# A change to a kernel

A Trainium2 kernel in raw Bass. Each change is traced through the code before it is run; then its result is given, and at the end why.

## The inputs

The reference program's inputs, by name, type and shape:

~~~text
L0_attn_x: float32 [8, 256, 128]
L0_attn_Wqkv: float32 [128, 384]
L0_attn_bqkv: float32 [384]
L0_attn_Wout: float32 [128, 128]
L0_attn_bout: float32 [128]
L0_ffn_gate_w: float32 [128, 16]
L0_ffn_gate_b: float32 [16]
L0_ffn_shared_wg: float32 [128, 64]
L0_ffn_shared_wu: float32 [128, 64]
L0_ffn_shared_wd: float32 [64, 128]
L0_ffn_experts_wg: float32 [16, 128, 64]
L0_ffn_experts_wu: float32 [16, 128, 64]
L0_ffn_experts_wd: float32 [16, 64, 128]
~~~

## The kernel

This version passes the check below. Parts that the changes do not touch are left out, as marked.

~~~python
import numpy as np
import concourse.bass as bass
from concourse import mybir
from contextlib import ExitStack
B, T, C, H, D = 8, 256, 128, 16, 8
E, I, TOPK = 16, 64, 2
P = 128
GB = 2
G = B // GB
GT = GB * T
NTB = GT // P
SB = T // P
NQ = 4
QB = H // NQ
NBLK = B * QB
LEAD = 4
NCH = E // 2 + 1
NCHUNKS = G * NCH
PRODUCTS = ((0, 0), (1, 0), (2, 0), (0, 1), (1, 1), (0, 2))
RUNS = (((0, 3, 0), (3, 2, 0), (5, 1, 0)), ((0, 3, 0), (3, 2, 1), (5, 1, 2)))
WRITES = sum(len(runs) for runs in RUNS)
TERMS = len(PRODUCTS)
PARTS = 3
KROWS = TERMS * D
MROW = 2 * KROWS
MROWS = 2 * PARTS
KALL = MROW + MROWS
SCALE = float(D) ** -0.5
EPS = 1e-5
CHLEAD = 6
FIRST, LAST = -CHLEAD, NBLK + 2
def late_a(blk):
    at = {("T1", b): 4 * b + 5 for b in range(B - 1)} | {("T1", B - 1): NBLK}
    at |= {("O1", g): 8 * g + 10 for g in range(G - 1)} | {("O1", G - 1): NBLK + 1}
    at |= {("G4a", 0): FIRST}
    for g in range(1, G):
        at |= {("G1", g): 8 * g - 13, ("G2a", g): 8 * g - 12, ("G3a", g): 8 * g - 10, ("G4a", g): 8 * g - 8}
    found = [what for what, where in at.items() if where == blk]
    assert len(found) < 2
    return found
def early_b(blk):
    at = {("T2", b): 4 * b + 6 for b in range(B - 1)} | {("T2", B - 1): NBLK + 1}
    at |= {("O2", g): 8 * g + 11 for g in range(G - 1)} | {("O2", G - 1): NBLK + 2}
    at |= {("G5", 0): FIRST, ("G6", 0): FIRST + 1}
    for g in range(1, G):
        at |= {("G4b", g): 8 * g - 12, ("G2b", g): 8 * g - 11, ("G3b", g): 8 * g - 9, ("G5", g): 8 * g - 8,
               ("G6", g): 8 * g - 7}
    found = [what for what, where in at.items() if where == blk]
    assert len(found) < 2
    return found
def bank_uses():
    a = {("G1", 0): 0, ("G2a", 0): 1, ("G3a", 0): 2}
    b = {("G2b", 0): 0, ("G3b", 0): 1, ("G4b", 0): 2}
    s = {}
    for blk in range(FIRST, LAST + 1):
        n, q = blk + CHLEAD, blk + LEAD
        for what in early_b(blk):
            b[what] = len(b)
        if n < NCHUNKS:
            a["hg", n] = len(a)
            b["hu", n] = len(b)
        for what in late_a(blk):
            a[what] = len(a)
        for i in range(NQ):
            if 0 <= q < NBLK:
                s["max", q * NQ + i] = len(s)
            if i == 1 and blk % 2 == 0 and blk // 2 + 1 in range(2 * B):
                s["M", blk // 2 + 1] = len(s)
    return a, b, s
def layer_kernel(nc, x, wqk, wv, bias, wout, gate_w, gate_b, swg, swu, swd, ewg, ewu, ewd,
                 cos, sin, ident, identb, iota, kones, out):
    f32, f32r, bf16, u32 = mybir.dt.float32, mybir.dt.float32r, mybir.dt.bfloat16, mybir.dt.uint32
    ALU = mybir.AluOpType
    ACT = mybir.ActivationFunctionType
    AX = mybir.AxisListType
    A_USE, B_USE, S_USE = bank_uses()
    q_dram = nc.dram_tensor("q_parts", [B, 4, NQ, KROWS, T], bf16).ap()
    k_dram = nc.dram_tensor("k_parts", [B, 4, NQ, KROWS, T], bf16).ap()
    w_dram = nc.dram_tensor("route_w", [G, E, GT], f32).ap()
    ctx = ExitStack()
    with ctx:
        def sb(name, shape, dt=f32):
            return ctx.enter_context(nc.sbuf_tensor(name, shape, dt))
        def ps(name):
            return ctx.enter_context(nc.psum_tensor(name, [P, 512], f32))
        def sem(name):
            return ctx.enter_context(nc.semaphore(name))
# ... lines 88 to 107 left out
        xT_hi, xT_lo = sb("xT_hi", [P, 2, GT], f32r), sb("xT_lo", [P, 2, GT], f32r)
# ... lines 109 to 119 left out
        pv_sb = sb("pv_sb", [P, 2, T])
# ... lines 121 to 123 left out
        th = sb("th", [P, 2, GT])
        gu = sb("gu", [P, 2, GT])
        hid_hi, hid_lo = sb("hid_hi", [P, 2, GT], f32r), sb("hid_lo", [P, 2, GT], f32r)
# ... lines 127 to 130 left out
        top, topi = sb("top", [P, NTB, 8]), sb("topi", [P, NTB, 8], u32)
        topf = sb("topf", [P, NTB, TOPK])
        den2 = sb("den2", [P, NTB, 1])
        wsel = sb("wsel", [P, NTB, TOPK, E])
        wtok = sb("wtok", [P, NTB, E])
        wT = sb("wT", [NTB * E, P])
        wbc = sb("wbc", [P, 2, E // 2, GT])
        stage = wbc[:, 1].rearrange("p c t -> p (c t)")
# ... lines 139 to 142 left out
        PV, FA, FB, Y = ps("PV"), ps("FA"), ps("FB"), ps("Y")
# ... lines 144 to 150 left out
        xhi_ready, xlo_ready = sem("xhi_ready"), sem("xlo_ready")
# ... lines 152 to 155 left out
        md_ready = sem("md_ready")
        s1_ready, s1_read, s2_ready, exp_done = sem("s1_ready"), sem("s1_read"), sem("s2_ready"), sem("exp_done")
        pv_done, pv_copied = sem("pv_done"), sem("pv_copied")
        fa_ready, fa_read, fb_ready, fb_read = sem("fa_ready"), sem("fa_read"), sem("fb_ready"), sem("fb_read")
        th_ready, gu_weighted, hid_hi_ready, hid_ready = sem("th_ready"), sem("gu_weighted"), sem("hid_hi_ready"), sem("hid_ready")
        down_done, y_copied, z_ready, o_ready, out_done = sem("down_done"), sem("y_copied"), sem("z_ready"), sem("o_ready"), sem("out_done")
        wtok_ready, wd_done, wbc_ld = sem("wtok_ready"), sem("wd_done"), [sem("wbc_ld0"), sem("wbc_ld1")]
        dve_step, pool_step = sem("dve_step"), sem("pool_step")
        block = ctx.enter_context(nc.Block())
        def chunk_group(n):
            return n // NCH, n % NCH
        def chunk_cols(c):
            return (0, I) if c == 0 else (I + (c - 1) * P, I + c * P)
# ... lines 169 to 179 left out
        def _(sp):
# ... lines 181 to 202 left out
            def load_hats(h):
                b, half = h // 2, h % 2
                slot = b % 2
                sp.wait_ge(scratch_done[slot], 16 * WRITES * (b // GB + 1))
                if h < 4:
                    sp.wait_ge(hat_zeroed, 2)
                else:
                    sp.wait_ge(s2_ready, 2 * NQ * (h - 3))
                for r in range(2):
                    rows = slice(KROWS * r, KROWS * (r + 1))
                    pairs = slice(NQ * half, NQ * (half + 1))
                    for hat, dram in ((q_hat[rows, slot, pairs, :], q_dram), (k_hat[rows, slot, pairs, r, :], k_dram)):
                        sp.dma_start(hat, dram[b, 2 * half + r].rearrange("j k t -> k j t")).then_inc(hat_ld[h % 4], 16)
            def load_max(h):
                sp.wait_ge(s1_read, S_USE["M", h] + 1)
                if h >= 4:
                    sp.wait_ge(s2_ready, 2 * NQ * (h - 3))
                half = h % 2
                sp.dma_start(q_hat[MROW:KALL, (h // 2) % 2, NQ * half:NQ * (half + 1), :],
                             mT[0:MROWS * NQ, h % 2, :]).then_inc(max_ld[h % 4], 16)
            def load_route(g):
# ... lines 224 to 227 left out
                if g >= 2:
                    sp.wait_ge(gu_weighted, NCH * (g - 1))
                for e2 in range(2):
                    src = w_dram[g].rearrange("(c z) t -> z c t", z=2)[e2].unsqueeze(0)
                    sp.dma_start(wbc[I * e2:I * (e2 + 1), g % 2],
                                 src.broadcast_to([I, E // 2, GT])).then_inc(wbc_ld[g % 2], 16)
            scratch(0)
            load_hats(0)
# ... lines 236 to 238 left out
            load_hats(2)
            load_hats(3)
            for blk in range(FIRST, LAST + 1):
                if blk % 2 == 0 and blk // 2 + 1 in range(2 * B):
                    load_max(blk // 2 + 1)
                if blk % 2 == 0 and blk // 2 + 3 in range(4, 2 * B):
                    load_hats(blk // 2 + 3)
                for g in range(1, G):
                    if 8 * g - 8 == blk:
                        scratch(GB * g)
                    if 8 * g - 7 == blk:
# ... lines 250 to 260 left out
        def _(pe):
# ... lines 262 to 265 left out
            def take_a(key):
                if A_USE[key]:
                    pe.wait_ge(fa_read, A_USE[key])
            def take_b(key):
                if B_USE[key]:
                    pe.wait_ge(fb_read, B_USE[key])
# ... lines 272 to 349 left out
            def maxima_to_rows(h):
                pe.wait_ge(md_ready, h + 1)
                if h == 0:
                    pe.wait_ge(ld_idb, 16)
                bank = take_s(("M", h)).bitcast(bf16)
                for t in range(SB):
                    last = nc.tensor.transpose(bank[0:MROWS * NQ, t * P:(t + 1) * P],
                                               md[:, t].rearrange("p r x j -> p (r x j)"), identb_sb[:])
                last.then_inc(s1_ready, 1)
# ... lines 359 to 382 left out
            def attend(q):
                b, r, hg = q // QB, q % 2, (q // 2) % 2
                if q % QB == 0:
                    pe.wait_ge(fa_read, A_USE["G4a", b // GB] + 1)
                    if b:
                        pe.wait_ge(pv_copied, b)
                pe.wait_ge(exp_done, NQ * (q + 1))
                for s in range(SB):
                    for j in range(NQ):
                        last = nc.tensor.matmul(PV[32 * j:32 * j + 32, hg * T:(hg + 1) * T],
                                                vx[:, (b // GB) % 2, SB * (b % GB) + s, r, NQ * hg + j, :],
                                                probs[:, (q % 2) * NQ + j, s * T:(s + 1) * T],
                                                start=(r == 0 and s == 0), stop=(r == 1 and s == SB - 1))
                last.then_inc(pv_done, 1)
            def up(n, which):
                g, c = chunk_group(n)
                lo, hi = chunk_cols(c)
                if n == 0:
                    pe.wait_ge(up_split, 2)
                if c == 0:
                    pe.wait_ge(xlo_ready, g + 1)
                if which == "hg":
                    take_a(("hg", n))
                    bank, w_hi, w_lo, done = FA, wg_hi, wg_lo, fa_ready
                else:
                    take_b(("hu", n))
                    bank, w_hi, w_lo, done = FB, wu_hi, wu_lo, fb_ready
                split_product(bank[0:hi - lo, :], w_hi[:, lo:hi], w_lo[:, lo:hi],
                              xT_hi[:, g % 2], xT_lo[:, g % 2]).then_inc(done, 1)
            def down(n):
                g, c = chunk_group(n)
                rows = I if c == 0 else P
                pe.wait_ge(hid_ready, n + 1)
                if n == 0:
                    pe.wait_ge(down_split, 2)
                if c == 0 and g:
                    pe.wait_ge(y_copied, g)
                split_product(Y[:], wd_hi[0:rows, c, :], wd_lo[0:rows, c, :], hid_hi[0:rows, n % 2, :],
                              hid_lo[0:rows, n % 2, :], c == 0, c == NCH - 1).then_inc(down_done, 1)
            fill_a("G1", 0)
            for kind in ("G2", "G3"):
# ... lines 424 to 426 left out
            for blk in range(FIRST, LAST + 1):
# ... lines 428 to 430 left out
                for i in range(NQ):
                    if 0 <= blk < NBLK:
                        exp_scores(blk, i)
                    if 0 <= q < NBLK:
                        max_scores(q, i)
                    if i == 0:
                        for kind, g in early_b(blk):
                            fill_b(kind, g)
                        if 0 <= blk - 1 < NBLK:
                            attend(blk - 1)
                    if i == 1:
                        if blk % 2 == 0 and blk // 2 + 1 in range(2 * B):
                            maxima_to_rows(blk // 2 + 1)
                        if n < NCHUNKS:
                            up(n, "hu")
                    if i == 2:
                        for kind, g in late_a(blk):
                            fill_a(kind, g)
                if 0 <= n - 1 < NCHUNKS:
                    down(n - 1)
        @block.scalar
        def _(act):
            act.dma_start(wg_sb[:, 0:I], swg).then_inc(ld_up, 16)
# ... lines 454 to 456 left out
            act.dma_start(wd_sb[0:I, 0, :], swd).then_inc(ld_down, 16)
            act.dma_start(wd_sb[:, 1:NCH, :], ewd).then_inc(ld_down, 16)
            act.dma_start(identb_sb[:], identb).then_inc(ld_idb, 16)
            act.dma_start(iota_sb[:], iota).then_inc(ld_iota, 16)
# ... lines 461 to 464 left out
            def read_a(kind, g):
                gp = g % 2
                if kind == "G1":
                    act.wait_ge(fa_ready, A_USE[kind, g] + 1)
                    nc.scalar.activation(xT_hi[:, gp, :], FA[:], ACT.Copy).then_inc(xhi_ready, 1)
                    if g == 0:
                        act.wait_ge(xlo_ready, 1)
                    nc.scalar.activation(xT[:, gp, :], FA[:], ACT.Copy).then_inc(fa_read, 1)
                elif kind == "G4a":
                    act.wait_ge(fa_ready, A_USE[kind, g] + 1)
                    if g == 0:
                        act.wait_ge(vx_const, 1)
                    v = FA[:].rearrange("p (t a r d) -> p t a r d", t=NTB, r=2, d=D)
                    nc.scalar.activation(vx[:, gp, :, 0, :, 0:D], v[:, :, :, 0, :], ACT.Copy)
                    nc.scalar.activation(vx[:, gp, :, 1, :, 2 * D:3 * D], v[:, :, :, 1, :], ACT.Copy).then_inc(fa_read, 1)
                elif kind == "O1":
                    act.wait_ge(fa_ready, A_USE[kind, g] + 1)
                    if g:
                        act.wait_ge(o_ready, g)
                    nc.scalar.activation(zT[:], FA[:], ACT.Identity, bias=bias_sb[:, 5:6]).then_inc(fa_read, 1)
            def read_b(kind, g):
                if kind == "G4b":
                    if g == 0:
                        act.wait_ge(ld_gate, 16 * (1 + NTB))
                    act.wait_ge(fb_ready, B_USE[kind, g] + 1)
                    nc.scalar.activation(logitT[:], FB[:, 0:P], ACT.Identity,
                                         bias=gateb_sb[:, 0:1]).then_inc(fb_read, 1)
                elif kind == "G5":
                    act.wait_ge(fb_ready, B_USE[kind, g] + 1)
                    nc.scalar.activation(sig[:].rearrange("p t e -> p (t e)"), FB[:, 0:P], ACT.Exp,
                                         scale=-1.0).then_inc(fb_read, 1)
                elif kind == "G6":
                    act.wait_ge(fb_ready, B_USE[kind, g] + 1)
                    if g:
                        act.wait_ge(wd_done, 16 * g)
                    nc.scalar.activation(wT[:], FB[0:NTB * E, 0:P], ACT.Copy).then_inc(fb_read, 1)
                    act.wait_ge(fb_read, B_USE[kind, g] + 1)
                    act.dma_start(w_dram[g].rearrange("e (b t) -> b e t", t=P), wT[:]).then_inc(wd_done, 16)
                elif kind == "T2":
                    act.wait_ge(fb_ready, B_USE[kind, g] + 1)
                    nc.scalar.activation(attnT[:, (g % GB) * T:(g % GB + 1) * T], FB[:, 0:T], ACT.Identity,
                                         bias=bias_sb[:, 4:5]).then_inc(fb_read, 1)
                elif kind == "O2":
                    act.wait_ge(fb_ready, B_USE[kind, g] + 1)
                    nc.scalar.activation(zT[:], FB[:], ACT.Copy).then_inc(fb_read, 1)
# ... lines 510 to 514 left out
            act.wait_ge(ld_up, 64)
            nc.scalar.activation(wg_hi[:], wg_sb, ACT.Copy).then_inc(up_hi_ready, 1)
            nc.scalar.activation(wu_hi[:], wu_sb, ACT.Copy).then_inc(up_hi_ready, 1)
            act.wait_ge(stats_ready, 2)
            nc.scalar.activation(std[:, 1:], veps[:, 1:], ACT.Sqrt).then_inc(std_ready, 1)
            act.wait_ge(ld_down, 32)
            nc.scalar.activation(wd_hi[0:I, 0, :], wd_sb[0:I, 0, :], ACT.Copy)
            nc.scalar.activation(wd_hi[:, 1:, :], wd_sb[:, 1:, :], ACT.Copy).then_inc(down_hi_ready, 1)
            act.wait_ge(ld_bias, 16)
            read_b("G4b", 0)
            def exponentials(head):
                act.wait_ge(s2_ready, head + 1)
                if head >= 2 * NQ and head % NQ == 0:
                    act.wait_ge(pv_done, head // NQ - 1)
                nc.scalar.activation(probs[:, head % (2 * NQ), :], S2[head % 2][:], ACT.Exp,
                                     scale=SCALE).then_inc(exp_done, 1)
            for blk in range(FIRST, LAST + 1):
                n = blk + CHLEAD
                for i in range(NQ):
                    if 0 <= blk < NBLK:
                        exponentials(blk * NQ + i)
                    if i == 0:
                        if n < NCHUNKS:
                            rows = I if n % NCH == 0 else P
                            act.wait_ge(fa_ready, A_USE["hg", n] + 1)
                            if n >= 2:
                                act.wait_ge(fb_read, B_USE["hu", n - 2] + 1)
                            nc.scalar.activation(th[0:rows, n % 2, :], FA[0:rows, :], ACT.Tanh,
                                                 scale=0.5).then_inc(th_ready, 1)
                        for kind, g in early_b(blk):
                            read_b(kind, g)
                    if i == 1 and 0 <= n - 1 < NCHUNKS:
                        rows = I if (n - 1) % NCH == 0 else P
                        act.wait_ge(gu_weighted, n)
                        if n >= 3:
                            act.wait_ge(down_done, n - 2)
                        nc.scalar.activation(hid_hi[0:rows, (n - 1) % 2, :], gu[0:rows, (n - 1) % 2, :],
                                             ACT.Copy).then_inc(hid_hi_ready, 1)
                    if i == 1 and n - 2 >= 0 and n - 2 < NCHUNKS and (n - 2) % NCH == NCH - 1:
                        g = (n - 2) // NCH
                        act.wait_ge(down_done, NCH * (g + 1))
                        nc.scalar.activation(yT[:, g % 2, :], Y[:], ACT.Copy).then_inc(y_copied, 1)
                    if i == 1 and blk >= 1 and blk % QB == 0:
                        b = blk // QB - 1
                        act.wait_ge(pv_done, QB * (b + 1))
                        if b:
                            act.wait_ge(fa_ready, A_USE["T1", b - 1] + 1)
                        nc.scalar.activation(pv_sb[:].rearrange("p a t -> p (a t)"), PV[:], ACT.Copy).then_inc(pv_copied, 1)
                    if i == 2:
                        for kind, g in late_a(blk):
                            read_a(kind, g)
        @block.vector
        def _(dve):
            steps = [0]
            def after(instruction):
                steps[0] += 1
                instruction.then_inc(dve_step, 1)
                dve.wait_ge(dve_step, steps[0])
            def moments(gs):
                for g in gs:
                    dve.wait_ge(ld_x[g], 16)
                    for t in range(NTB):
                        last = nc.vector.bn_stats(stats[:, g, t, :], x_sb[:, g, t, :])
                after(last)
            def variances(gs):
# ... lines 580 to 583 left out
                nc.vector.tensor_scalar(veps[:, gs[0]:gs[-1] + 1], mv[:, gs[0]:gs[-1] + 1, :, 1], EPS, None,
                                        ALU.add).then_inc(stats_ready, 1)
            def inverse_std(gs, count):
                dve.wait_ge(std_ready, count)
                after(nc.vector.reciprocal(rstd[:, gs[0]:gs[-1] + 1], std[:, gs[0]:gs[-1] + 1]))
            def normalise(g):
                if g >= 2:
                    dve.wait_ge(resid_ready, g - 1)
                for t in range(NTB):
                    nc.vector.tensor_scalar(xn[:, g % 2, t, :], x_sb[:, g, t, :], mv[:, g, t, 0:1],
                                            rstd[:, g, t:t + 1], ALU.subtract, ALU.mult).then_inc(xn_ready, 1)
            def route(g, stage):
                s16, t2 = sig[:, :, 0:E], top[:, :, 0:TOPK]
                if stage == 0:
                    dve.wait_ge(fb_read, B_USE["G5", g] + 1)
                    after(nc.vector.tensor_scalar(s16, s16, 1.0, None, ALU.add))
                    after(nc.vector.reciprocal(s16, s16))
                    for t in range(NTB):
                        last = nc.vector.max(top[:, t, :], sig[:, t, 0:E])
                    after(last)
                elif stage == 1:
                    for t in range(NTB):
                        last = nc.vector.max_index(topi[:, t, :], top[:, t, :], sig[:, t, 0:E])
                    after(nc.vector.tensor_tensor(den2[:], top[:, :, 0:1], top[:, :, 1:2], ALU.add))
                    after(nc.vector.tensor_copy(topf[:], topi[:, :, 0:TOPK]))
                elif stage == 2:
                    after(nc.vector.reciprocal(den2[:], den2[:]))
                    if g == 0:
                        dve.wait_ge(ld_iota, 16)
                    after(nc.vector.tensor_tensor(
                        wsel[:], iota_sb[:].unsqueeze(1).unsqueeze(1).broadcast_to([P, NTB, TOPK, E]),
                        topf[:].unsqueeze(3).broadcast_to([P, NTB, TOPK, E]), ALU.is_equal))
                    after(nc.vector.tensor_tensor(wsel[:], wsel[:], t2.unsqueeze(3).broadcast_to([P, NTB, TOPK, E]),
                                                  ALU.mult))
                elif stage == 3:
                    after(nc.vector.tensor_tensor(wtok[:], wsel[:, :, 0, :], wsel[:, :, 1, :], ALU.add))
                    nc.vector.scalar_tensor_tensor(wtok[:], wtok[:], 0.5, den2[:].broadcast_to([P, NTB, E]),
                                                   ALU.mult, ALU.mult).then_inc(wtok_ready, 1)
            def negate_maxima(h):
                slot, half = (h // 2) % 2, h % 2
                dve.wait_ge(s1_read, S_USE["max", 2 * NQ * (h + 1) - 1] + 1)
                m = mx[:, slot, half].rearrange("p t r j -> p (t r) j")
                part = [md[:, :, :, k, :].rearrange("p t r j -> p (t r) j") for k in range(PARTS)]
                left = mrest[:].rearrange("p (a j) -> p a j", j=NQ)
                after(nc.vector.tensor_scalar(part[0], m, -1.0, None, ALU.mult))
                after(nc.vector.scalar_tensor_tensor(left, m, -1.0, part[0], ALU.mult, ALU.subtract))
                after(nc.vector.tensor_copy(part[1], left))
                nc.vector.tensor_tensor(part[2], left, part[1], ALU.subtract).then_inc(md_ready, 1)
            def maxima_to_rows(h):
                if h >= 2:
                    dve.wait_ge(max_ld[(h - 2) % 4], 16 * ((h - 2) // 4 + 1))
                use = S_USE["M", h]
                dve.wait_ge(s1_ready, use + 1)
                nc.vector.tensor_copy(mT[0:MROWS * NQ, h % 2, :],
                                      S1[use % 2].bitcast(bf16)[0:MROWS * NQ, 0:T]).then_inc(s1_read, 1)
            def read_a(kind, g):
                if kind in ("G2a", "G3a"):
                    w = 0 if kind == "G2a" else 1
                    if g:
                        dve.wait_ge(parts_done[1], 2 * g - 1 + w)
                    else:
                        dve.wait_ge(ld_rope, 32)
                        dve.wait_ge(ld_bias, 16)
                    dve.wait_ge(fa_ready, A_USE[kind, g] + 1)
                    nc.vector.scalar_tensor_tensor(rope[:, w, 0, :], FA[:], bias_sb[:, 2 * w:2 * w + 1], cos_sb[:],
                                                   ALU.add, ALU.mult).then_inc(fa_read, 1)
                elif kind == "T1":
                    dve.wait_ge(fa_ready, A_USE[kind, g] + 1)
                    both = FA[:].rearrange("p (u a k) -> p u a k", u=2 * SB, k=2 * D)
                    after(nc.vector.reciprocal(rden[:], both[:, :, :, D]))
                    if g:
                        dve.wait_ge(fb_ready, B_USE["T2", g - 1] + 1)
                    nc.vector.tensor_tensor(attn[:].rearrange("p t (u a d) -> p (t u) a d", u=2, d=D),
                                            both[:, :, :, 0:D],
                                            rden[:].unsqueeze(3).broadcast_to([P, 2 * SB, 2 * NQ, D]),
                                            ALU.mult).then_inc(fa_read, 1)
            def read_b(kind, g):
                if kind in ("G2b", "G3b"):
                    w = 0 if kind == "G2b" else 1
                    dve.wait_ge(fb_ready, B_USE[kind, g] + 1)
                    nc.vector.scalar_tensor_tensor(rope[:, w, 1, :], FB[:], bias_sb[:, 2 * w + 1:2 * w + 2], sin_sb[:],
                                                   ALU.add, ALU.mult).then_inc(fb_read, 1)
# ... lines 666 to 669 left out
            normalise(0)
            dve.wait_ge(wqk_hi_ready, 1)
            nc.vector.tensor_tensor(wqk_lo[:], wqk_sb[:], wqk_hi[:].bitcast(f32), ALU.subtract).then_inc(wqk_split, 1)
            moments([1, 2])
            dve.wait_ge(xhi_ready, 1)
            nc.vector.tensor_tensor(xT_lo[:, 0, :], FA[:], xT_hi[:, 0, :].bitcast(f32), ALU.subtract).then_inc(xlo_ready, 1)
            moments([3])
            for w, kind in enumerate(("G2", "G3")):
# ... lines 678 to 680 left out
                read_b(kind + "b", 0)
                dve.wait_ge(fa_read, A_USE[kind + "a", 0] + 1)
                dve.wait_ge(fb_read, B_USE[kind + "b", 0] + 1)
                split(nc.vector, dve, after, w, 0, 0)
            inverse_std(list(range(1, G)), 2)
            for blk in range(FIRST, LAST + 1):
                n, q = blk + CHLEAD, blk + LEAD
                for g in range(1, G):
                    if 8 * g - 13 == blk:
                        normalise(g)
                maxima = blk // 2 + 1 if blk % 2 == 0 and blk // 2 + 1 in range(2 * B) else None
                routed = [g for kind, g in early_b(blk) if kind == "G5"]
                if maxima is not None:
                    negate_maxima(maxima)
                for i in range(NQ):
                    if 0 <= q < NBLK:
                        use = S_USE["max", q * NQ + i]
                        dve.wait_ge(s1_ready, use + 1)
                        nc.vector.tensor_reduce(mx[:, (q // QB) % 2, (q // 2) % 2, :, q % 2, i],
                                                S1[use % 2][:].rearrange("p (t s) -> p t s", t=SB),
                                                axis=AX.X, op=ALU.max).then_inc(s1_read, 1)
                    if i == 0:
                        for kind, g in early_b(blk):
                            read_b(kind, g)
                    if n < NCHUNKS and i == 1:
                        rows = I if n % NCH == 0 else P
                        dve.wait_ge(th_ready, n + 1)
                        nc.vector.scalar_tensor_tensor(th[0:rows, n % 2, :], th[0:rows, n % 2, :], 1.0,
                                                       FA[0:rows, :], ALU.add, ALU.mult).then_inc(fa_read, 1)
                    if maxima is not None and i == 1:
                        maxima_to_rows(maxima)
                    if n < NCHUNKS and i == 2:
                        dve.wait_ge(fb_ready, B_USE["hu", n] + 1)
                        dve.wait_ge(fa_read, A_USE["hg", n] + 1)
                        if n >= 2:
                            dve.wait_ge(hid_ready, n - 1)
                        nc.vector.tensor_tensor(gu[0:rows, n % 2, :], FB[0:rows, :], th[0:rows, n % 2, :],
                                                ALU.mult).then_inc(fb_read, 1)
                    for g in routed:
                        route(g, i)
                for kind, g in late_a(blk):
                    read_a(kind, g)
        @block.gpsimd
        def _(pool):
            steps = [0]
            def after(instruction):
                steps[0] += 1
                instruction.then_inc(pool_step, 1)
                pool.wait_ge(pool_step, steps[0])
            nc.gpsimd.memset(gatew_sb[:], 0.0)
            nc.gpsimd.memset(gateb_sb[:], 0.0).then_inc(gate_zeroed, 1)
            nc.gpsimd.memset(k_hat[0:MROW, 1].rearrange("p a r t -> p (a r t)").bitcast(u32), 0).then_inc(hat_zeroed, 1)
            after(nc.gpsimd.memset(vx[:].rearrange("p g t r a k -> p (g t r a k)"), 0.0))
            for r in range(2):
                last = nc.gpsimd.memset(vx[:, :, :, r, :, 2 * D * r + D:2 * D * r + 2 * D].rearrange(
                    "p g t a k -> p (g t) a k"), 1.0)
            last.then_inc(vx_const, 1)
            for k, (w, hi, lo) in enumerate(((wg_sb, wg_hi, wg_lo), (wu_sb, wu_hi, wu_lo))):
                pool.wait_ge(up_hi_ready, k + 1)
                nc.gpsimd.tensor_tensor(lo[:], w, hi[:].bitcast(f32), ALU.subtract).then_inc(up_split, 1)
            pool.wait_ge(down_hi_ready, 1)
            for rows, cs in ((slice(0, I), slice(0, 1)), (slice(0, P), slice(1, NCH))):
                nc.gpsimd.tensor_tensor(wd_lo[rows, cs, :], wd_sb[rows, cs, :], wd_hi[rows, cs, :].bitcast(f32),
                                        ALU.subtract).then_inc(down_split, 1)
            def split_batch(w, g, slot):
                kind = ("G2", "G3")[w]
                pool.wait_ge(fa_read, A_USE[kind + "a", g] + 1)
                pool.wait_ge(fb_read, B_USE[kind + "b", g] + 1)
                split(nc.gpsimd, pool, after, w, g, slot)
            def residual(g):
                pool.wait_ge(xn_ready, NTB * (g + 1))
                if g >= 2:
                    pool.wait_ge(out_done, 16 * (g - 1))
                nc.gpsimd.tensor_tensor(resid[:, g % 2], x_sb[:, g], xn[:, g % 2], ALU.add).then_inc(resid_ready, 1)
            for w in range(2):
                split_batch(w, 0, 1)
            for blk in range(FIRST, LAST + 1):
                n = blk + CHLEAD
                if 0 <= n - 1 < NCHUNKS:
                    rows, k = I if (n - 1) % NCH == 0 else P, (n - 1) % 2
                    pool.wait_ge(hid_hi_ready, n)
                    nc.gpsimd.tensor_tensor(hid_lo[0:rows, k, :], gu[0:rows, k, :], hid_hi[0:rows, k, :].bitcast(f32),
                                            ALU.subtract).then_inc(hid_ready, 1)
                if n < NCHUNKS:
                    g, c = chunk_group(n)
                    pool.wait_ge(fb_read, B_USE["hu", n] + 1)
                    if c == 0:
                        nc.gpsimd.tensor_scalar(gu[0:I, n % 2, :], gu[0:I, n % 2, :], 0.5, 1.0,
                                                ALU.mult, ALU.mult).then_inc(gu_weighted, 1)
                    else:
                        pool.wait_ge(wbc_ld[g % 2], 32 * (g // 2 + 1))
                        nc.gpsimd.tensor_tensor(gu[:, n % 2, :], gu[:, n % 2, :], wbc[:, g % 2, c - 1, :],
                                                ALU.mult).then_inc(gu_weighted, 1)
                for kind, g in early_b(blk):
                    if kind == "O2":
                        pool.wait_ge(fb_read, B_USE[kind, g] + 1)
                        flat = resid[:, g % 2].rearrange("p t c -> p (t c)")
                        pool.wait_ge(resid_ready, g + 1)
                        nc.gpsimd.tensor_tensor(flat, flat, zT[:], ALU.add).then_inc(o_ready, 1)
                for kind, g in late_a(blk):
                    if kind == "G1":
                        pool.wait_ge(fa_read, A_USE[kind, g] + 1)
                        nc.gpsimd.tensor_tensor(xT_lo[:, g % 2, :], xT[:, g % 2, :], xT_hi[:, g % 2, :].bitcast(f32),
                                                ALU.subtract).then_inc(xlo_ready, 1)
                    if kind == "O1":
                        pool.wait_ge(fa_read, A_USE[kind, g] + 1)
                        pool.wait_ge(y_copied, g + 1)
                        nc.gpsimd.tensor_tensor(zT[:], zT[:], yT[:, g % 2, :], ALU.add).then_inc(z_ready, 1)
                for g in range(1, G):
                    for step, (w, slot) in enumerate(((0, 0), (0, 1), (1, 0), (1, 1))):
                        if 8 * g - 11 + step == blk:
                            split_batch(w, g, slot)
                if blk in (FIRST + 2, 8, 16, 24):
                    residual(max(blk, 0) // 8)
    return nc
def score_order():
    half, parity, j, d = np.unravel_index(np.arange(C), (2, 2, NQ, D))
    return (8 * half + 2 * j + parity) * D + d
def rope_tables():
# ... lines 800 to 803 left out
    return (np.tile(np.cos(angle).astype(np.float32), (1, GB)),
            np.tile((np.sin(angle) * sign).astype(np.float32), (1, GB)))
def kernel(**inputs):
# ... lines 807 to 819 left out
    arrays = {
# ... lines 821 to 832 left out
        "iota": np.tile(np.arange(E, dtype=np.float32), (P, 1)),
# ... lines 834 to 837 left out
    for name, array in arrays.items():
        array = np.ascontiguousarray(array)
        feeds[f"in_{name}"] = array
        args.append(nc.dram_tensor(f"in_{name}", array.shape, mybir.dt.from_np(array.dtype), kind="ExternalInput").ap())
    args.append(nc.dram_tensor("out", [G, P, NTB, C], mybir.dt.float32, kind="ExternalOutput").ap())
# ... lines 843 to 846 left out
~~~

## The check

Each version is built for the chip and then run in the instruction-level simulator with its race detector on. The run must end, and the outputs must be finite and agree with the reference within bounds. A version can fail by a data race, a semaphore race, a deadlock, NaN or inf, wrong values, a read of memory that it has not written, or a refusal by the build. The simulator fills memory that was never written with NaN and refuses most reads of bytes that still belong to an earlier tile.

## Change 1, to the kernel above

~~~diff
--- before.py
+++ after.py
@@ -28,6 +28,7 @@
 SCALE = float(D) ** -0.5
 EPS = 1e-5
 CHLEAD = 6
+ROUTE_STAGES = 7
 FIRST, LAST = -CHLEAD, NBLK + 2
 def late_a(blk):
     at = {("T1", b): 4 * b + 5 for b in range(B - 1)} | {("T1", B - 1): NBLK}
@@ -43,29 +44,39 @@
     at |= {("O2", g): 8 * g + 11 for g in range(G - 1)} | {("O2", G - 1): NBLK + 2}
     at |= {("G5", 0): FIRST, ("G6", 0): FIRST + 1}
     for g in range(1, G):
-        at |= {("G4b", g): 8 * g - 12, ("G2b", g): 8 * g - 11, ("G3b", g): 8 * g - 9, ("G5", g): 8 * g - 8,
+        at |= {("G4b", g): 8 * g - 12, ("G2b", g): 8 * g - 11, ("G5", g): 8 * g - 9, ("G3b", g): 8 * g - 8,
                ("G6", g): 8 * g - 7}
     found = [what for what, where in at.items() if where == blk]
     assert len(found) < 2
     return found
+def negated_half(blk):
+    return blk // 2 + 1 if blk % 2 == 0 and blk // 2 + 1 in range(2 * B) else None
+def transposed_half(blk):
+    return negated_half(blk - 1)
+def route_stages(blk, i):
+    if blk == FIRST:
+        return [(0, stage) for stage in {2: range(0, 3), 3: range(3, ROUTE_STAGES)}.get(i, ())]
+    return [(g, stage) for g in range(1, G) for stage in range(ROUTE_STAGES)
+            if (8 * g - 9) * NQ + 2 + stage == blk * NQ + i]
 def bank_uses():
     a = {("G1", 0): 0, ("G2a", 0): 1, ("G3a", 0): 2}
     b = {("G2b", 0): 0, ("G3b", 0): 1, ("G4b", 0): 2}
     s = {}
     for blk in range(FIRST, LAST + 1):
         n, q = blk + CHLEAD, blk + LEAD
+        if n < NCHUNKS:
+            a["hg", n] = len(a)
         for what in early_b(blk):
             b[what] = len(b)
-        if n < NCHUNKS:
-            a["hg", n] = len(a)
-            b["hu", n] = len(b)
         for what in late_a(blk):
             a[what] = len(a)
+        if n < NCHUNKS:
+            b["hu", n] = len(b)
         for i in range(NQ):
             if 0 <= q < NBLK:
                 s["max", q * NQ + i] = len(s)
-            if i == 1 and blk % 2 == 0 and blk // 2 + 1 in range(2 * B):
-                s["M", blk // 2 + 1] = len(s)
+            if i == 0 and transposed_half(blk) is not None:
+                s["M", transposed_half(blk)] = len(s)
     return a, b, s
 def layer_kernel(nc, x, wqk, wv, bias, wout, gate_w, gate_b, swg, swu, swd, ewg, ewu, ewd,
                  cos, sin, ident, identb, iota, kones, out):
@@ -131,6 +142,7 @@
         top, topi = sb("top", [P, NTB, 8]), sb("topi", [P, NTB, 8], u32)
         topf = sb("topf", [P, NTB, TOPK])
         den2 = sb("den2", [P, NTB, 1])
+        tsel = sb("tsel", [P, NTB, TOPK])
         wsel = sb("wsel", [P, NTB, TOPK, E])
         wtok = sb("wtok", [P, NTB, E])
         wT = sb("wT", [NTB * E, P])
@@ -434,20 +446,20 @@
                     if 0 <= q < NBLK:
                         max_scores(q, i)
                     if i == 0:
+                        if 0 <= blk - 1 < NBLK:
+                            attend(blk - 1)
+                        if transposed_half(blk) is not None:
+                            maxima_to_rows(transposed_half(blk))
+                    if i == 1:
                         for kind, g in early_b(blk):
                             fill_b(kind, g)
-                        if 0 <= blk - 1 < NBLK:
-                            attend(blk - 1)
-                    if i == 1:
-                        if blk % 2 == 0 and blk // 2 + 1 in range(2 * B):
-                            maxima_to_rows(blk // 2 + 1)
-                        if n < NCHUNKS:
-                            up(n, "hu")
+                        if 0 <= n - 2 < NCHUNKS:
+                            down(n - 2)
                     if i == 2:
                         for kind, g in late_a(blk):
                             fill_a(kind, g)
-                if 0 <= n - 1 < NCHUNKS:
-                    down(n - 1)
+                    if i == 3 and n < NCHUNKS:
+                        up(n, "hu")
         @block.scalar
         def _(act):
             act.dma_start(wg_sb[:, 0:I], swg).then_inc(ld_up, 16)
@@ -533,43 +545,49 @@
                 for i in range(NQ):
                     if 0 <= blk < NBLK:
                         exponentials(blk * NQ + i)
-                    if i == 0:
-                        if n < NCHUNKS:
-                            rows = I if n % NCH == 0 else P
-                            act.wait_ge(fa_ready, A_USE["hg", n] + 1)
-                            if n >= 2:
-                                act.wait_ge(fb_read, B_USE["hu", n - 2] + 1)
-                            nc.scalar.activation(th[0:rows, n % 2, :], FA[0:rows, :], ACT.Tanh,
-                                                 scale=0.5).then_inc(th_ready, 1)
+                    if i == 0 and n < NCHUNKS:
+                        rows = I if n % NCH == 0 else P
+                        act.wait_ge(fa_ready, A_USE["hg", n] + 1)
+                        if n >= 2:
+                            act.wait_ge(fb_read, B_USE["hu", n - 2] + 1)
+                        nc.scalar.activation(th[0:rows, n % 2, :], FA[0:rows, :], ACT.Tanh,
+                                             scale=0.5).then_inc(th_ready, 1)
+                    if i == 1:
                         for kind, g in early_b(blk):
                             read_b(kind, g)
-                    if i == 1 and 0 <= n - 1 < NCHUNKS:
+                        if blk >= 1 and blk % QB == 0:
+                            b = blk // QB - 1
+                            act.wait_ge(pv_done, QB * (b + 1))
+                            if b:
+                                act.wait_ge(fa_ready, A_USE["T1", b - 1] + 1)
+                            nc.scalar.activation(pv_sb[:].rearrange("p a t -> p (a t)"), PV[:], ACT.Copy).then_inc(pv_copied, 1)
+                    if i == 2 and 0 <= n - 1 < NCHUNKS:
                         rows = I if (n - 1) % NCH == 0 else P
                         act.wait_ge(gu_weighted, n)
                         if n >= 3:
                             act.wait_ge(down_done, n - 2)
                         nc.scalar.activation(hid_hi[0:rows, (n - 1) % 2, :], gu[0:rows, (n - 1) % 2, :],
                                              ACT.Copy).then_inc(hid_hi_ready, 1)
-                    if i == 1 and n - 2 >= 0 and n - 2 < NCHUNKS and (n - 2) % NCH == NCH - 1:
+                    if i == 2 and 0 <= n - 2 < NCHUNKS and (n - 2) % NCH == NCH - 1:
                         g = (n - 2) // NCH
                         act.wait_ge(down_done, NCH * (g + 1))
+                        if g >= 2:
+                            act.wait_ge(z_ready, g - 1)
                         nc.scalar.activation(yT[:, g % 2, :], Y[:], ACT.Copy).then_inc(y_copied, 1)
-                    if i == 1 and blk >= 1 and blk % QB == 0:
-                        b = blk // QB - 1
-                        act.wait_ge(pv_done, QB * (b + 1))
-                        if b:
-                            act.wait_ge(fa_ready, A_USE["T1", b - 1] + 1)
-                        nc.scalar.activation(pv_sb[:].rearrange("p a t -> p (a t)"), PV[:], ACT.Copy).then_inc(pv_copied, 1)
-                    if i == 2:
+                    if i == 3:
                         for kind, g in late_a(blk):
                             read_a(kind, g)
         @block.vector
         def _(dve):
             steps = [0]
-            def after(instruction):
+            def step(instruction):
                 steps[0] += 1
                 instruction.then_inc(dve_step, 1)
+            def settled():
                 dve.wait_ge(dve_step, steps[0])
+            def after(instruction):
+                step(instruction)
+                settled()
             def moments(gs):
                 for g in gs:
                     dve.wait_ge(ld_x[g], 16)
@@ -596,39 +614,54 @@
                 s16, t2 = sig[:, :, 0:E], top[:, :, 0:TOPK]
                 if stage == 0:
                     dve.wait_ge(fb_read, B_USE["G5", g] + 1)
-                    after(nc.vector.tensor_scalar(s16, s16, 1.0, None, ALU.add))
-                    after(nc.vector.reciprocal(s16, s16))
+                    step(nc.vector.tensor_scalar(s16, s16, 1.0, None, ALU.add))
+                elif stage == 1:
+                    settled()
+                    step(nc.vector.reciprocal(s16, s16))
+                elif stage == 2:
+                    settled()
                     for t in range(NTB):
                         last = nc.vector.max(top[:, t, :], sig[:, t, 0:E])
-                    after(last)
-                elif stage == 1:
+                    step(last)
+                elif stage == 3:
+                    settled()
                     for t in range(NTB):
                         last = nc.vector.max_index(topi[:, t, :], top[:, t, :], sig[:, t, 0:E])
-                    after(nc.vector.tensor_tensor(den2[:], top[:, :, 0:1], top[:, :, 1:2], ALU.add))
-                    after(nc.vector.tensor_copy(topf[:], topi[:, :, 0:TOPK]))
-                elif stage == 2:
-                    after(nc.vector.reciprocal(den2[:], den2[:]))
+                    step(nc.vector.tensor_tensor(den2[:], top[:, :, 0:1], top[:, :, 1:2], ALU.add))
+                elif stage == 4:
+                    settled()
+                    nc.vector.tensor_copy(topf[:], topi[:, :, 0:TOPK])
+                    step(nc.vector.reciprocal(den2[:], den2[:]))
+                elif stage == 5:
+                    settled()
+                    nc.vector.scalar_tensor_tensor(tsel[:], t2, 0.5, den2[:].broadcast_to([P, NTB, TOPK]), ALU.mult, ALU.mult)
                     if g == 0:
                         dve.wait_ge(ld_iota, 16)
-                    after(nc.vector.tensor_tensor(
+                    step(nc.vector.tensor_tensor(
                         wsel[:], iota_sb[:].unsqueeze(1).unsqueeze(1).broadcast_to([P, NTB, TOPK, E]),
                         topf[:].unsqueeze(3).broadcast_to([P, NTB, TOPK, E]), ALU.is_equal))
-                    after(nc.vector.tensor_tensor(wsel[:], wsel[:], t2.unsqueeze(3).broadcast_to([P, NTB, TOPK, E]),
+                elif stage == 6:
+                    settled()
+                    after(nc.vector.tensor_tensor(wsel[:], wsel[:], tsel[:].unsqueeze(3).broadcast_to([P, NTB, TOPK, E]),
                                                   ALU.mult))
-                elif stage == 3:
-                    after(nc.vector.tensor_tensor(wtok[:], wsel[:, :, 0, :], wsel[:, :, 1, :], ALU.add))
-                    nc.vector.scalar_tensor_tensor(wtok[:], wtok[:], 0.5, den2[:].broadcast_to([P, NTB, E]),
-                                                   ALU.mult, ALU.mult).then_inc(wtok_ready, 1)
-            def negate_maxima(h):
+                    nc.vector.tensor_tensor(wtok[:], wsel[:, :, 0, :], wsel[:, :, 1, :], ALU.add).then_inc(wtok_ready, 1)
+            def negate_maxima(h, stage):
                 slot, half = (h // 2) % 2, h % 2
-                dve.wait_ge(s1_read, S_USE["max", 2 * NQ * (h + 1) - 1] + 1)
                 m = mx[:, slot, half].rearrange("p t r j -> p (t r) j")
                 part = [md[:, :, :, k, :].rearrange("p t r j -> p (t r) j") for k in range(PARTS)]
                 left = mrest[:].rearrange("p (a j) -> p a j", j=NQ)
-                after(nc.vector.tensor_scalar(part[0], m, -1.0, None, ALU.mult))
-                after(nc.vector.scalar_tensor_tensor(left, m, -1.0, part[0], ALU.mult, ALU.subtract))
-                after(nc.vector.tensor_copy(part[1], left))
-                nc.vector.tensor_tensor(part[2], left, part[1], ALU.subtract).then_inc(md_ready, 1)
+                if stage == 0:
+                    dve.wait_ge(s1_read, S_USE["max", 2 * NQ * (h + 1) - 1] + 1)
+                    step(nc.vector.tensor_scalar(part[0], m, -1.0, None, ALU.mult))
+                elif stage == 1:
+                    settled()
+                    step(nc.vector.scalar_tensor_tensor(left, m, -1.0, part[0], ALU.mult, ALU.subtract))
+                elif stage == 2:
+                    settled()
+                    step(nc.vector.tensor_copy(part[1], left))
+                elif stage == 3:
+                    settled()
+                    nc.vector.tensor_tensor(part[2], left, part[1], ALU.subtract).then_inc(md_ready, 1)
             def maxima_to_rows(h):
                 if h >= 2:
                     dve.wait_ge(max_ld[(h - 2) % 4], 16 * ((h - 2) // 4 + 1))
@@ -688,10 +721,6 @@
                 for g in range(1, G):
                     if 8 * g - 13 == blk:
                         normalise(g)
-                maxima = blk // 2 + 1 if blk % 2 == 0 and blk // 2 + 1 in range(2 * B) else None
-                routed = [g for kind, g in early_b(blk) if kind == "G5"]
-                if maxima is not None:
-                    negate_maxima(maxima)
                 for i in range(NQ):
                     if 0 <= q < NBLK:
                         use = S_USE["max", q * NQ + i]
@@ -699,27 +728,32 @@
                         nc.vector.tensor_reduce(mx[:, (q // QB) % 2, (q // 2) % 2, :, q % 2, i],
                                                 S1[use % 2][:].rearrange("p (t s) -> p t s", t=SB),
                                                 axis=AX.X, op=ALU.max).then_inc(s1_read, 1)
-                    if i == 0:
+                    if negated_half(blk) is not None:
+                        negate_maxima(negated_half(blk), i)
+                    if i == 0 and 0 <= n - 1 < NCHUNKS:
+                        m = n - 1
+                        rows = I if m % NCH == 0 else P
+                        dve.wait_ge(fb_ready, B_USE["hu", m] + 1)
+                        dve.wait_ge(fa_read, A_USE["hg", m] + 1)
+                        if m >= 2:
+                            dve.wait_ge(hid_ready, m - 1)
+                        nc.vector.tensor_tensor(gu[0:rows, m % 2, :], FB[0:rows, :], th[0:rows, m % 2, :],
+                                                ALU.mult).then_inc(fb_read, 1)
+                    if i == 0 and transposed_half(blk) is not None:
+                        maxima_to_rows(transposed_half(blk))
+                    if i == 1:
+                        if n < NCHUNKS:
+                            rows = I if n % NCH == 0 else P
+                            dve.wait_ge(th_ready, n + 1)
+                            nc.vector.scalar_tensor_tensor(th[0:rows, n % 2, :], th[0:rows, n % 2, :], 1.0,
+                                                           FA[0:rows, :], ALU.add, ALU.mult).then_inc(fa_read, 1)
                         for kind, g in early_b(blk):
                             read_b(kind, g)
-                    if n < NCHUNKS and i == 1:
-                        rows = I if n % NCH == 0 else P
-                        dve.wait_ge(th_ready, n + 1)
-                        nc.vector.scalar_tensor_tensor(th[0:rows, n % 2, :], th[0:rows, n % 2, :], 1.0,
-                                                       FA[0:rows, :], ALU.add, ALU.mult).then_inc(fa_read, 1)
-                    if maxima is not None and i == 1:
-                        maxima_to_rows(maxima)
-                    if n < NCHUNKS and i == 2:
-                        dve.wait_ge(fb_ready, B_USE["hu", n] + 1)
-                        dve.wait_ge(fa_read, A_USE["hg", n] + 1)
-                        if n >= 2:
-                            dve.wait_ge(hid_ready, n - 1)
-                        nc.vector.tensor_tensor(gu[0:rows, n % 2, :], FB[0:rows, :], th[0:rows, n % 2, :],
-                                                ALU.mult).then_inc(fb_read, 1)
-                    for g in routed:
-                        route(g, i)
-                for kind, g in late_a(blk):
-                    read_a(kind, g)
+                    if i == 2:
+                        for kind, g in late_a(blk):
+                            read_a(kind, g)
+                    for g, stage in route_stages(blk, i):
+                        route(g, stage)
         @block.gpsimd
         def _(pool):
             steps = [0]
@@ -756,21 +790,21 @@
                 split_batch(w, 0, 1)
             for blk in range(FIRST, LAST + 1):
                 n = blk + CHLEAD
-                if 0 <= n - 1 < NCHUNKS:
-                    rows, k = I if (n - 1) % NCH == 0 else P, (n - 1) % 2
-                    pool.wait_ge(hid_hi_ready, n)
-                    nc.gpsimd.tensor_tensor(hid_lo[0:rows, k, :], gu[0:rows, k, :], hid_hi[0:rows, k, :].bitcast(f32),
-                                            ALU.subtract).then_inc(hid_ready, 1)
-                if n < NCHUNKS:
-                    g, c = chunk_group(n)
-                    pool.wait_ge(fb_read, B_USE["hu", n] + 1)
+                m = n - 1
+                if 0 <= m < NCHUNKS:
+                    g, c = chunk_group(m)
+                    pool.wait_ge(fb_read, B_USE["hu", m] + 1)
                     if c == 0:
-                        nc.gpsimd.tensor_scalar(gu[0:I, n % 2, :], gu[0:I, n % 2, :], 0.5, 1.0,
+                        nc.gpsimd.tensor_scalar(gu[0:I, m % 2, :], gu[0:I, m % 2, :], 0.5, 1.0,
                                                 ALU.mult, ALU.mult).then_inc(gu_weighted, 1)
                     else:
                         pool.wait_ge(wbc_ld[g % 2], 32 * (g // 2 + 1))
-                        nc.gpsimd.tensor_tensor(gu[:, n % 2, :], gu[:, n % 2, :], wbc[:, g % 2, c - 1, :],
+                        nc.gpsimd.tensor_tensor(gu[:, m % 2, :], gu[:, m % 2, :], wbc[:, g % 2, c - 1, :],
                                                 ALU.mult).then_inc(gu_weighted, 1)
+                    rows = I if c == 0 else P
+                    pool.wait_ge(hid_hi_ready, m + 1)
+                    nc.gpsimd.tensor_tensor(hid_lo[0:rows, m % 2, :], gu[0:rows, m % 2, :], hid_hi[0:rows, m % 2, :].bitcast(f32),
+                                            ALU.subtract).then_inc(hid_ready, 1)
                 for kind, g in early_b(blk):
                     if kind == "O2":
                         pool.wait_ge(fb_read, B_USE[kind, g] + 1)
@@ -787,8 +821,8 @@
                         pool.wait_ge(y_copied, g + 1)
                         nc.gpsimd.tensor_tensor(zT[:], zT[:], yT[:, g % 2, :], ALU.add).then_inc(z_ready, 1)
                 for g in range(1, G):
-                    for step, (w, slot) in enumerate(((0, 0), (0, 1), (1, 0), (1, 1))):
-                        if 8 * g - 11 + step == blk:
+                    for w, slot, early in ((0, 0, 11), (0, 1, 10), (1, 0, 8), (1, 1, 7)):
+                        if blk == 8 * g - early:
                             split_batch(w, g, slot)
                 if blk in (FIRST + 2, 8, 16, 24):
                     residual(max(blk, 0) // 8)
~~~

### Trace

1. Hunks, in order.
- Constants: `ROUTE_STAGES = 7`.
- `early_b`: G5 of group g moves to 8g-9, G3b to 8g-8.
- New helpers `negated_half`, `transposed_half`, `route_stages`.
- `bank_uses`: FA lists hg, then late uses. FB lists early uses, then hu. The S list puts M after the i=0 maximum, one block later.
- `tsel`, 64 B per partition.
- PE: attend and transposes at i=0, `fill_b` and `down(n - 2)` at i=1, `fill_a` at i=2, `up(n, "hu")` at i=3.
- ACT: early reads and PV copy at i=1, hid_hi and Y copy at i=2, late reads at i=3, a new `z_ready` wait.
- DVE: `step`/`settled`, seven route stages, four negate stages, gu one block later, late reads at i=2.
- Pool: gu weighting and hid_lo both for m = n-1; w=1 splits at 8g-8 and 8g-7.

2. Do two early uses share a block, which the assert would refuse? For g≥1, modulo 8: G4b 4, G2b 5, G5 7, G3b 0, G6 1, O2 3, T2 2 or 6. Group 0 has G5 at -6 and G6 at -5; G4b of group 1 is at -4. The last T2 and O2 sit at 33 and 34. No clash occurs.

3. Does the S1 rotation agree on PE and DVE? At i=0 PE issues `max_scores(q, i)`, attend, then `maxima_to_rows`; DVE reduces, then copies the transpose. `bank_uses` appends max, then M. Half 0 is negated at block -2 and transposed at -1; half 15 at 28 and 29. `md_ready` comes from stage 3 at i=3, and PE waits `md_ready, h + 1` in the next block. Rewriting md for h+1 at block 2h follows DVE's `dve.wait_ge(s1_ready, use + 1)` at 2h-1, so PE has read md. Agreed. SP's `load_max(h)` merely waits longer, and its exponentials start at block 2h.

4. Do unwaited steps leave a DVE read-after-write open? The Trainium skill's VectorE page says a same-engine read-after-write needs a wait. Stage 0 steps the add, stage 1 begins `settled()`; likewise the reciprocal before the max and the max before max_index. Stage 3's max_index calls precede the stepped den2 add, stage 4's topf copy precedes the stepped reciprocal, and stage 5's tsel precedes the stepped wsel, all on a FIFO queue. Each next stage settles on the total step count, so interleaved negate steps cannot satisfy it early. `tsel` is written in stage 5 before stage 6 reads it. The value is 0.5·top/den, the same product as before.

5. Does the routing finish in time? Group 1: G5 at block -1, i=1; stage 0 at (-1, 2); stage 6 at flat index -4+2+6=4, block 1, i=0. G6 fills at block 1, i=1. For group 0, the stages occupy i=2 and i=3 of block -6, and G6 is at -5. Pool first needs wbc for chunk 1 at block -4. SP's route loads for groups 2 and 3 follow G6 at 9 and 17, while chunks 19 and 28 are weighted at 14 and 23. No cycle appears there.

6. Does FB hang? hu n fills at i=3; DVE reads it at i=0 of the next block; the early use fills at i=1 and is read at i=1; the next hu fills at i=3. `take_b` waits on exactly that order. DVE's gu for m waits `hid_ready, m - 1`, supplied by Pool in the preceding block. PE's `down(n - 2)` waits `hid_ready` n-1, also from the preceding block's Pool work. ACT's hid_hi waits `down_done, n - 2`, reached by down(n-3) one block earlier. These advance.

7. Are the two-slot buffers th, gu, hid and yT still guarded? th n waits fb_read of hu n-2, its last reader. gu m waits hid_lo of m-2. hid_hi chunk n-1 waits the down of chunk n-3. yT for g=2 waits `z_ready, 1`, from O1 of group 0 at block 10, before block 22. All closed by printed waits.

8. `xT_hi`, `xT_lo`: shape [P, 2, GT], slot g % 2. Readers include `up`: `xT_hi[:, g % 2], xT_lo[:, g % 2]`. Writers are ACT's G1 `nc.scalar.activation(xT_hi[:, gp, :], FA[:], ACT.Copy)` and, for g≥1, Pool's xT_lo subtraction. ACT's only wait for g≥1 is `act.wait_ge(fa_ready, A_USE[kind, g] + 1)`, so the protection is that every PE reader of group g-2 is issued before the G1 fill. Does moving hu to i=3 preserve that?
- Group 2: G1 at 8·2-13=3; the last chunk of group 0 is n=8, at block 2. Both up products precede block 3. Preserved.
- Group 3: G1 at 8·3-13=11; the last chunk of group 1 is n=17, at block 17-6=11. They are in the same block.

9. Follow block 11. At i=2 PE runs `fill_a("G1", 3)`, whose fa_ready ACT awaits. At i=3 PE issues `exp_scores(11, 3)`, the max scores, then `up(17, "hu")`. `chunk_group(17)` is (1, 8), so this product reads xT_hi[:, 1] and xT_lo[:, 1]. ACT at i=3 runs `exponentials(47)`, which waits for the s2_ready of exp_scores, then `read_a("G1", 3)`, which writes xT_hi[:, 1]. Both waited-for products precede hu 17 on PE. In the old order, hu 17 was at i=1, before the G1 fill, so fa_ready covered it.

10. Could another wait order the pair? `up` at c=8 has no xlo_ready wait, only `take_b(("hu", n))`. There is no early use at block 11 except O2 of group 0 (8·0+11), read by ACT at i=1; hu 17 therefore waits for that read, which precedes G1 on ACT and gives no later edge. ACT waits on neither fb_ready nor fb_read of hu 17 before G1; its th wait at block 11 is for hu 15. The unseen insides of `fill_a` run on PE ahead of hu 17 and cannot order ACT after it. Pool's xT_lo subtraction for G1 waits only `fa_read` of G1, so it too may overwrite the low part while hu 17 reads it. The two accesses are unordered in both directions.

11. Remaining places: PV copy at i=1 of block 4b+4 follows attend at i=0, and T1 comes at 4b+5, or at i=2 of block 32 for the last batch. Pool's later w=1 splits match G3b at 8g-8, and G3a of the next group waits `parts_done[1]`. The bodies of `split` and `scratch` are left out; the printed waits show no cycle.

12. Weighing: the schedule reaches block 11 without an apparent hang or refusal. There ACT, then Pool, rewrite slot 1 of xT while PE's second product of chunk 17 still needs group 1's data. No semaphore orders them on any schedule, and wrong values would be a consequence of that. The forecast is a data race on xT_hi, with xT_lo beside it.

Verdict before the run: it fails with a data race (chance of passing: 4 in 100).

### Result

The version failed with a data race.

~~~text
RaceCondition: Single-core race (core 0)
WRITE(xT_hi) without proper synchronization with prior op READ(xT_hi) which is PE instruction #580, but this WRITE is only synchronized with PE instructions through #576.
Prior Instruction I-1160 :  PE Matmult out=[dt.float32@FB_set:[[512, 128], [1, 512]]] in=[dt.float32r@xT_hi_set+512:[[1024, 128], [1, 512]], dt.float32r@wu_lo_set+960:[[1088, 128], [1, 128]]] start_tensor_calc=False stop_tensor_calc=False tile_size=(128, 128) tile_position=(0, 0) 
Current Instruction I-2500 : ACT Activation wait:S[fa_ready]>=34 out=[dt.float32r@xT_hi_set+512:[[1024, 128], [1, 512]]] in=[dt.float32@FA_set:[[512, 128], [1, 512]], 0, 1, 0] func=ActivationFunctionType.Copy  update:S[xhi_ready]++1
~~~

## Trying a fix

Steps 8 to 10 found this fault. The ACT write waits for `fa_ready` 34, which covers PE only through #576; the unfinished read is #580, the `wu_lo` product of chunk 17 into FB. G1 needs that product's own `fb_ready` count, and Pool's `xT_lo` write then follows through `fa_read`.

~~~diff
--- before.py
+++ after.py
@@ -479,4 +479,6 @@
                 if kind == "G1":
                     act.wait_ge(fa_ready, A_USE[kind, g] + 1)
+                    if g >= 2:
+                        act.wait_ge(fb_ready, B_USE["hu", NCH * (g - 1) - 1] + 1)
                     nc.scalar.activation(xT_hi[:, gp, :], FA[:], ACT.Copy).then_inc(xhi_ready, 1)
                     if g == 0:
~~~

For groups 2 and 3 the wait names chunks 8 and 17, the last readers of the reused slot, so both halves of xT are rewritten after them. The new risk is a cycle at block 11: hu 17 needs FB freed by the O2 read, which ACT issues at i=1, and earlier exponentials, all ahead of the wait. Later `fb_ready` increments come from PE in order. No space is added. A second fault in the left-out bodies remains possible. Chance of passing: 85 in 100.

The patched version passed the check.

The pass confirms that the `fb_ready` wait closes the reported race without a deadlock under the check; the patched version was not run on a chip. It cures the fault. For group 2 it repeats an order that `fa_ready` already gave. For group 3 it gives up the overlap of the G1 copies with chunk 17's second product. No run tested the `xT_lo` overwrite by itself. The try credits the reach to #576 to `fa_ready` 34 alone. ACT has by then also waited in `exponentials(47)` for `s2_ready`, which PE raises in `exp_scores(11, 3)`, after the G1 fill (its body is left out), so `fa_ready` 34 by itself reaches less far; both waits stop short of hu 17.

## Why change 1 failed

The rule that decides the case is in the Trainium skill's overview: engines run independently, and unsynchronised access to the same memory is a real hazard. A wait on one engine covers another engine's instruction only if it counts that instruction or one, on any engine, that is ordered after it. No wait ahead of the G1 write covers hu 17, so a chip could read group 3's values in chunk 17 (not run).

The trace in hindsight. The forecast was right, for the right cause. Steps 8 to 10 decided it.

Step 1 is false in "`tsel`, 64 B per partition": NTB is 4, so 4·2·4 = 32 B. Nothing rested on it. Step 6 is false in "supplied by Pool in the preceding block": DVE's gu for m runs in block m - 5, and Pool raises `hid_ready` to m - 1 with chunk m - 2, in block m - 7, two blocks earlier. The wait is met all the same.

The result confirms the xT_hi race. The xT_lo race of step 10 is inferred from the printed waits, as the message names only xT_hi; the patched version closes it through `fa_read`. Step 10 set `fill_a`, left out, aside by PE order, and the message bears that out. Step 11 left `split` and `scratch` unread; the patched version ran without a fault in them.

To carry over. When a read of a reused buffer moves later on its engine, check whether the waits ahead of the next write to that buffer still cover the read, above all the last read before each reuse.
